# A change to a kernel

A Trainium2 kernel in raw Bass. Each change is traced through the code before it is run; then its result is given, and at the end why.

## The inputs

From the reference program:

~~~python
kernel_name = 'mk_macaron_d2_jaxref_r8_d2c130'
~~~

The reference program's inputs, by name, type and shape:

~~~text
L0_attn_x: float32 [8, 512, 128]
L0_attn_W_in: float32 [400, 128]
L0_attn_conv_w: float32 [384, 4]
L0_attn_conv_b: float32 [384]
L0_attn_A_param: float32 [16]
L0_attn_dt_bias: float32 [16]
L0_attn_W_out: float32 [128, 128]
L0_ffn_w_gate: float32 [8, 128]
L0_ffn_W1: float32 [8, 128, 512]
L0_ffn_b1: float32 [8, 512]
L0_ffn_W2: float32 [8, 512, 128]
L0_ffn_b2: float32 [8, 128]
L1_attn_W_q: float32 [128, 128]
L1_attn_W_k: float32 [128, 128]
L1_attn_W_v: float32 [128, 128]
L1_ffn_wqkv: float32 [2, 128, 1536]
L1_ffn_q_scale: float32 [2, 64]
L1_ffn_k_scale: float32 [2, 64]
L1_ffn_wo: float32 [2, 512, 128]
L1_ffn_ln_g: float32 [2, 128]
L1_ffn_ln_b: float32 [2, 128]
L1_ffn_w1: float32 [2, 128, 682]
L1_ffn_b1: float32 [2, 682]
L1_ffn_w2: float32 [2, 341, 128]
L1_ffn_b2: float32 [2, 128]
~~~

## The kernel

This version passes the check below. Parts that the changes do not touch are left out, as marked.

~~~python
import math
from contextlib import ExitStack
import numpy as np
import concourse.bass as bass
from concourse import mybir
F32 = mybir.dt.float32
F32R = mybir.dt.float32r
BF16 = mybir.dt.bfloat16
ALU = mybir.AluOpType
ACT = mybir.ActivationFunctionType
AX = mybir.AxisListType
P = 128
NB = 8
T = 512
TT = T // P
NE = 8
HC = 4
# ... lines 18 to 20 left out
WIN = 64
NW = T // WIN
HP = 4
NHD = 8
DH = 64
HID = 341
MC = 3
# ... lines 28 to 34 left out
GROUP = 4
# ... lines 36 to 40 left out
ROWS = NE * REGION + P
# ... lines 42 to 50 left out
START = 1
class Phase(ExitStack):
# ... lines 53 to 56 left out
    def sem(self, name):
        self.sems.append(self.nc.alloc_semaphore(name=name))
        return self.sems[-1]
# ... lines 60 to 62 left out
    def block(self):
        engines = (self.nc.tensor, self.nc.scalar, self.nc.vector, self.nc.gpsimd)
        for i, s in enumerate(self.sems):
            engines[i % len(engines)].sem_inc(s, START)
# ... lines 67 to 84 left out
def store_phase(nc, m, out):
    with Phase(nc) as c:
        xout = c.enter_context(nc.sbuf_tensor("out_tokens", [P, NB * TT, P], F32))
        turned = c.sem("out_turned")
        ready = c.sem("out_ready")
# ... lines 90 to 93 left out
        def _(pe):
            for b in range(NB):
                if b >= 2:
                    pe.wait_ge(ready, b - 1)
# ... lines 98 to 102 left out
        def _(act):
            for b in range(NB):
                act.wait_ge(turned, b + 1)
                act.activation(xout[:, b * TT:(b + 1) * TT, :].rearrange("p t d -> p (t d)"),
                               m.ps[:, b % 2, :], ACT.Copy).then_inc(ready, 1)
        @block.sync
        def _(sp):
            for b in range(NB):
                sp.wait_ge(ready, b + 1)
                sp.dma_start(dst[:, b * TT:(b + 1) * TT, :], xout[:, b * TT:(b + 1) * TT, :]).then_inc(written, 16)
            sp.wait_ge(written, 16 * NB)
class Norm:
    def __init__(self, nc, c, m, name, cb, vb, shift=False, switch=False, own=True):
# ... lines 116 to 119 left out
        sem = lambda n: c.sem(f"{name}_{n}")
        self.taken, self.centred, self.squared = sem("taken"), sem("centred"), sem("squared")
        self.varied, self.logged, self.scaled, self.normed = sem("varied"), sem("logged"), sem("scaled"), sem("normed")
        self.zeroed = sem("zeroed")
    def start(self, eng):
        if self.shift:
            eng.memset(self.xs[P // 2:, 0:1], 0.0).then_inc(self.zeroed, 1)
            eng.wait_ge(self.zeroed, START + 1)
    def take(self, eng, n, src, b, after=None):
# ... lines 129 to 164 left out
def moe_phase(nc, m, app, w, route, x_sorted, y_tokens, x_in_hbm, consts):
    XB, UB, GB, YB = 0, [1, 2], [3, 4], [5, 6]
    TURNS, LB, PB, CB, BACK = 4, (4, 7), (5, 6), 6, (7, 0)
    ROUND = RING * GROUP
    NR, ODD = NTILE // ROUND, NTILE % ROUND
    ahead = lambda q, upto: q % GROUP == 1 and (upto == ROUND or q // GROUP + 1 < upto // GROUP)
    PART = 2
    GROUPS = [(0, 1), (1, NH_SEQ), (NH_SEQ, NB)]
# ... lines 173 to 177 left out
    with Phase(nc) as c:
        name = f"moe{app}"
        sb = lambda n, s, d=F32: c.enter_context(nc.sbuf_tensor(f"{name}_{n}", s, d))
        sem = lambda n: c.sem(f"{name}_{n}")
# ... lines 182 to 189 left out
        x_turned, xh_done, split, up_done, biased = (sem(n) for n in ("x_turned", "xh_done", "split", "up_done", "biased"))
# ... lines 191 to 237 left out
        parts = [slice(e, e + PART) for e in range(0, NE, PART)]
        half_of = lambda t, e: t[e.start // (NE // 2)][:, e.start % (NE // 2):e.start % (NE // 2) + e.stop - e.start]
        raw1_of, raw2_of = lambda e: half_of(raw1, e), lambda e: half_of(raw2, e)
        by_tile = lambda lo, hi: slice(lo * TT, hi * TT)
# ... lines 242 to 246 left out
        def _(pe):
# ... lines 248 to 259 left out
            def score(b):
# ... lines 261 to 265 left out
                for t in range(TT):
                    at = (b * TT + t) * NE
                    mm = pe.matmul(m.ps[:, LB[i % len(LB)], at:at + NE], m.x[:, b * T + t * P:b * T + (t + 1) * P], w.gate_c[:],
# ... lines 269 to 283 left out
            def turn_x(i, k):
                pe.wait_ge(x_in[k % RING], START + 16 * GROUP * (i + k // RING + 1))
                pe.wait_ge(split, START + RING * i + k)
# ... lines 287 to 289 left out
            def up(i, q, e):
                if q % GROUP == 0:
                    pe.wait_ge(split, START + RING * i + q // GROUP + 1)
# ... lines 293 to 304 left out
            def down(i, q, e):
# ... lines 306 to 309 left out
                for k in range(HC):
                    at = lambda n: flat[:, bass.ds(e * (HC * 2 * P) + k * 2 * P, n)]
                    pe.matmul(bank[:, :2 * P], gh[:, q % 2, k, :], at(2 * P), start=k == 0, stop=False)
                    mm = pe.matmul(bank[:, :P], gl[:, q % 2, k, :], at(P), start=False, stop=k == HC - 1)
                mm.then_inc(down_done, 1)
            def round_of(i, first=False, upto=ROUND):
                es = held(nc, mybir.EngineType.PE, route.owner, ROUND * i, upto + GROUP, NE - 1)
                for q in range(upto):
                    up(i, q, es[q + GROUP])
                    if ahead(q, upto):
# ... lines 320 to 363 left out
            pe.wait_ge(split, START + NTILE // GROUP)
# ... lines 365 to 372 left out
        def _(act):
# ... lines 374 to 378 left out
            def deviations(b):
                act.wait_ge(meaned, START + b + 1)
                for t in range(TT):
                    at = b * TT + t
                    sq = act.activation(squares[b % NH_SEQ][:, t, :], source(b)[:, t, :], ACT.Square, bias=nmean[:, at:at + 1],
                                        accum_out=spread[:, at:at + 1])
                sq.then_inc(squared, 1)
            def scales(i):
                at = by_tile(*GROUPS[i])
                act.wait_ge(squared, START + GROUPS[i][1])
                act.activation(spread_log[:, at], spread[:, at], ACT.Ln, bias=m.eps[:, 0:1], scale=1.0 / P).then_inc(logged, 1)
                act.wait_ge(logged, START + i + 1)
                act.activation(rstd[:, at], spread_log[:, at], ACT.Exp, scale=-0.5).then_inc(deviated, 1)
# ... lines 392 to 403 left out
            if first:
# ... lines 405 to 410 left out
                act.dma_start(m.before[:], consts["before"]).then_inc(rest_in, 16)
# ... lines 412 to 452 left out
            def round_of(i, first=False, upto=ROUND):
                for q in range(upto):
                    if ahead(q, upto):
# ... lines 456 to 476 left out
        def _(dve):
# ... lines 478 to 483 left out
            def means(b):
                at = by_tile(b, b + 1)
# ... lines 486 to 489 left out
                step(dve.tensor_reduce(sums[:, at], source(b), AX.X, ALU.add))
                dve.tensor_scalar(nmean[:, at], sums[:, at], -1.0 / P, None, ALU.mult).then_inc(meaned, 1)
# ... lines 492 to 502 left out
            def select(i):
                lo, hi = GROUPS[i]
                n = (hi - lo) * TT
                z, v, r, at = gap[:, by_tile(lo, hi), :], vote[:, :n, :], rest[:, :n, :], marked_at[:, :n]
# ... lines 507 to 510 left out
                step(dve.tensor_reduce(at, v, AX.X, ALU.max))
                step(dve.tensor_tensor(won[:, 0], v, wide(at), ALU.is_equal))
# ... lines 513 to 516 left out
                step(dve.tensor_reduce(at, v, AX.X, ALU.max))
                step(dve.tensor_tensor(won[:, 1], v, wide(at), ALU.is_equal))
# ... lines 519 to 532 left out
            def norms(b):
                for t in range(TT):
                    at = b * TT + t
                    xn = dve.tensor_scalar(route.xt[:, 0, b, t, :P], source(b)[:, t, :], nmean[:, at:at + 1], rstd[:, at:at + 1],
                                           ALU.add, ALU.mult)
                xn.then_inc(normed, 1)
            def positions(i):
                lo, hi = GROUPS[i]
                at, filled_to = by_tile(lo, hi), base[:, 0, :]
# ... lines 542 to 546 left out
                step(dve.tensor_tensor(got[:, :, :n, :], picked[:, :, at, :], pos[:, :n, :].unsqueeze(1).to_broadcast([P, TOP, n, NE]),
# ... lines 548 to 559 left out
            def tables():
                flat = lambda t: t[:].rearrange("o h e -> o (h e)")
                tile_no = m.steps[0:1, CAP // P:CAP // P + LATE]
                def sum_to(lo, hi):
                    n = hi - lo
                    step(dve.tensor_tensor(prior[:, lo:hi], m.before[0:1].unsqueeze(1).to_broadcast([1, n, NE, NE]),
# ... lines 566 to 593 left out
                step(dve.tensor_copy(route.rows[:, GROUP:GROUP + EARLY], row[:, 0, :EARLY]), False)
                step(dve.tensor_copy(route.rows[:, GROUP + EARLY:], row[:, 1, :]), False)
# ... lines 596 to 609 left out
            step(dve.memset(route.rows[:, :GROUP], 0), False)
# ... lines 611 to 652 left out
            def keep_x(i, k):
                dve.wait_ge(xh_done, START + RING * i + k + 1)
                dve.tensor_copy(goal[:, bass.ds(ROUND * i + GROUP * k, GROUP)], xs[:, k % RING, :, P]).then_inc(aimed, 1)
                dve.tensor_tensor(xl[:, k % 2, :, :].rearrange("p t d -> p (t d)"), m.ps[:, XB, :],
                                  xh[:, k % 2, :, :].rearrange("p t d -> p (t d)"), ALU.subtract).then_inc(split, 1)
# ... lines 658 to 672 left out
            def round_of(i, first=False, upto=ROUND):
                es = held(nc, mybir.EngineType.DVE, route.owner, ROUND * i, upto + GROUP, NE - 1)
                for q in range(upto):
# ... lines 676 to 678 left out
                    if ahead(q, upto):
# ... lines 680 to 748 left out
        def _(sp):
            def load(n, at):
# ... lines 751 to 756 left out
                for t in range(GROUP):
                    sp.dma_start(xs[:, n % RING, t, :], x_sorted[bass.ds(at[t], P), :]).then_inc(x_in[n % RING], 16)
            def rows_of(n):
                return held(nc, mybir.EngineType.SP, route.rows, GROUP * (n + 1), GROUP, ROWS - P)
# ... lines 761 to 767 left out
            if first:
# ... lines 769 to 771 left out
                for i, e in enumerate(parts):
                    sp.dma_start(raw1_of(e), consts["L0_ffn_W1"][e].rearrange("e d h -> d e h")).then_inc(w1_in[i], 16)
                    for k in range(e.start, e.stop):
                        sp.dma_start(raw2_of(slice(k, k + 1))[:, 0, :, :], consts["L0_ffn_W2"][k].rearrange("(k p) d -> p k d", p=P)).then_inc(w2_in[i], 16)
# ... lines 776 to 780 left out
            at = held(nc, mybir.EngineType.SP, tails, 0, NE, ROWS - P)
            for e in range(NE):
                sp.dma_start(x_sorted[bass.ds(at[e], P), :], m.blank[:]).then_inc(m.tail_out, 16)
# ... lines 784 to 793 left out
def moe_route(nc, c):
# ... lines 795 to 797 left out
    route.owner, route.rows = sb("owner", [1, NTILE + GROUP], mybir.dt.int32), sb("rows", [1, NTILE + GROUP], mybir.dt.int32)
# ... lines 799 to 810 left out
def ssm_phase(nc, m, ins, route):
    with Phase(nc) as c:
        sb = lambda n, s, d=F32: c.enter_context(nc.sbuf_tensor(f"ssm_{n}", s, d))
        sem = lambda n: c.sem(f"ssm_{n}")
# ... lines 815 to 838 left out
        ins_in, zeroed, stepped, conved = sem("ins_in"), sem("zeroed"), sem("stepped"), sem("conv_in")
# ... lines 840 to 849 left out
        def _(sp):
            for t, n in LOADS:
                sp.dma_start(t[:], ins[n]).then_inc(ins_in, 16)
            sp.wait_ge(zeroed, START + 1)
# ... lines 854 to 858 left out
        def _(pool):
            pool.memset(w_dt[:], 0.0).then_inc(zeroed, 1)
            pool.memset(raw[:, :, 0:3], 0.0).then_inc(zeroed, 1)
# ... lines 862 to 928 left out
        def _(act):
# ... lines 930 to 948 left out
            act.wait_ge(zeroed, START + 2)
# ... lines 950 to 965 left out
        def _(dve):
# ... lines 967 to 1022 left out
            dve.sem_inc(cx_done, 1)
# ... lines 1024 to 1080 left out
def gated_weights(nc, c, m):
    ws = []
    sb = lambda n, s, d=F32: c.enter_context(nc.sbuf_tensor(n, s, d))
    m.both_bf, m.masks = sb("both_bf", [P, P], BF16), sb("masks_bf", [P, 2, T], BF16)
    m.tiny, m.unscale = sb("tiny", [P, 1]), sb("unscale", [P, 2])
    for l in range(2):
# ... lines 1087 to 1092 left out
        w.tables = sb(f"tables{l}", [P, TT, 4, DH])
        ws.append(w)
    return ws
def gated_setup_phase(nc, m, ws, ins):
    WAYS, WB = 3, 0
    with Phase(nc) as c:
        sb = lambda n, s, d=F32: c.enter_context(nc.sbuf_tensor(f"last_{n}", s, d))
        sem = lambda n: c.sem(f"last_{n}")
# ... lines 1101 to 1103 left out
        scales, lnw, b1 = sb("qk_scales", [P, 2, 4, DH]), sb("ln_w", [P, 2, 2]), sb("b1_raw", [P, 2, 2 * MC])
# ... lines 1105 to 1110 left out
        def _(sp):
# ... lines 1112 to 1119 left out
            sp.dma_start(raw_masks[:], ins["masks"]).then_inc(extras_in, 16)
# ... lines 1121 to 1128 left out
        def _(pool):
            def weights(l):
# ... lines 1131 to 1135 left out
                pool.tensor_copy(m.masks[:], raw_masks[:])
                pool.wait_ge(rest_in, START + REST)
                pool.tensor_tensor(w.tables[:], w.tables[:], scales[:, l, :, :].unsqueeze(1).to_broadcast([P, TT, 4, DH]),
# ... lines 1139 to 1145 left out
        def _(dve):
# ... lines 1147 to 1154 left out
            for k in range(2):
                for r in range(2):
                    rows = slice(r * WIN, (r + 1) * WIN)
                    dve.tensor_copy(m.both_bf[rows, k * WIN:(k + 1) * WIN], m.ident[rows, rows])
# ... lines 1159 to 1168 left out
            dve.tensor_tensor(w.tables[:], w.tables[:], scales[:, 0, :, :].unsqueeze(1).to_broadcast([P, TT, 4, DH]), ALU.mult).then_inc(steps[0], 1)
# ... lines 1170 to 1175 left out
            split_weights(dve, [(raw1, w.w1h[:], w.w1l[:])], steps[0], done + 2)
        @block.tensor
        def _(pe):
            def bias(l):
                pe.wait_ge(rest_in, START + REST)
                pe.wait_ge(cleared, START + 1)
                pe.wait_ge(raw_in[l], START + 32)
                for i in range(2 * MC):
                    lo = (i // MC) * HID + (i % MC) * MW
                    n = min(MW, HID - (i % MC) * MW)
                    at = l * 2 * MC + i
                    mm = pe.matmul(m.ps[:n, WB, at:at + 1], raw1s[:, l, lo:lo + n], lnw[:, l, 1:2], start=True, stop=True)
                mm.then_inc(biased, 1)
            for lo in range(0, NB, WAYS):
                for b in range(lo, min(lo + WAYS, NB)):
                    lns[b % WAYS].centre(pe, b // WAYS, m.x[:, b * T:(b + 1) * T])
                for b in range(lo, min(lo + WAYS, NB)):
                    lns[b % WAYS].variance(pe, b // WAYS)
            bias(0)
            bias(1)
        @block.scalar
        def _(act):
            act.preload_act_table_set(EXP_LN)
            for lo in range(0, NB, WAYS):
                for b in range(lo, min(lo + WAYS, NB)):
                    lns[b % WAYS].square(act, b // WAYS)
                for b in range(lo, min(lo + WAYS, NB)):
                    lns[b % WAYS].scale(act, b // WAYS)
def macaron_phase(nc, m, app, ws, route):
    A, K, S, O, V, F, G = 0, 1, 2, 4, 5, 6, 7
    NT = T // P
    NI = 2 * NB
    NU = NI * NT
    H2 = 2
    width = [MW, MW, HID - 2 * MW]
    PV_BASE = START + NT
    live = lambda k: not isinstance(k, int) or 0 <= k < NU
    there = lambda j: not isinstance(j, int) or 0 <= j < NI
    with Phase(nc) as c:
        name = f"mac{app}"
        sb = lambda n, s, d=F32: c.enter_context(nc.sbuf_tensor(f"{name}_{n}", s, d))
        sem = lambda n: c.sem(f"{name}_{n}")
        hs = sb("hs", [P, T])
        hh, hl = sb("hh", [P, T], F32R), sb("hl", [P, T], F32R)
        spare = route.pool
        turned = spare[:, :4 * T].rearrange("q (i k t) -> q i k t", i=2, k=2)
        sums, squares = (spare[:, i * T:(i + 2) * T].rearrange("q (k t) -> q k t", k=2) for i in (4, 6))
        ss, rn, rc = sb("ss", [P, 2, NHD]), sb("rn", [P, 2, NHD]), sb("rc", [P, 2, NHD])
        qkn = sb("qkn", [P, 2, 2, T])
        qt, kt = sb("qt", [P, HP, P]), sb("kt", [P, HP, WIN + T])
        v, v_even = sb("v", [P, NT, NHD, DH]), sb("v_even", [P, NT, NHD, DH])
        probs, nmax = sb("probs", [P, H2, HP, P]), sb("nmax", [P, H2, HP])
        psum, prec = sb("psum", [P, H2, HP]), sb("prec", [P, H2, HP])
        pts, ot = sb("pts", [P, H2, T]), sb("ot", [P, HP, P])
        fs, fq, fr, fn = sb("fs", [P, T]), sb("fq", [P, T]), sb("fr", [P, T]), sb("fn", [P, T])
        fh, fl = sb("fh", [P, T], F32R), sb("fl", [P, T], F32R)
        gate = sb("gate", [P, MC, T])
        prod = spare[:, 8 * T:(8 + MC) * T].rearrange("q (i t) -> q i t", i=MC)
        zeroed, blanked = sem("zeroed"), sem("blanked")
        taken, hi_done, split = sem("taken"), sem("hi_done"), sem("split")
        qk_projected, v_projected = sem("qk_projected"), sem("v_projected")
# ... lines 1237 to 1243 stand in the diff
        pv_done, ot_kept, y_done, u_done, v_kept = sem("pv_done"), sem("ot_kept"), sem("y_done"), sem("u_done"), sem("v_kept")
        v_copied = [sem(f"v_copied{t}") for t in range(NT)]
        f_taken, f_centred, f_squared, f_varied = sem("f_taken"), sem("f_centred"), sem("f_squared"), sem("f_varied")
        f_logged, f_scaled, f_normed, f_upped, f_split = sem("f_logged"), sem("f_scaled"), sem("f_normed"), sem("f_upped"), sem("f_split")
        up_done, gelued, gated, down_done, f_added, x_done = (
            sem("up_done"), sem("gelued"), sem("gated"), sem("down_done"), sem("f_added"), sem("x_done"))
        block = c.block()
        V_MOVES = [16 if t == 0 else 32 for t in range(NT)]
        layer = lambda j, lay: j // NB if isinstance(j, int) else lay
        start_of = lambda j, lay: (j - NB * layer(j, lay)) * T
        @block.tensor
        def _(pe):
            def project(k, j, t, lay, which):
                if not live(k):
                    return
                w = ws[layer(j, lay)]
                cols = slice(t * P, (t + 1) * P)
                x = hh[:, cols], hl[:, cols]
                if which == 2:
                    pe.wait_ge(v_kept, START + k)
                    if t == 2 and there(j - 2):
                        pe.wait_ge(gelued, START + MC * (j - 1))
                    mm3(pe, m.ps[:, V, :], x, (w.h[:, 2, :], w.l[:, 2, :])).then_inc(v_projected, 1)
                    return
                if which == 1 and t % 2 == 0:
                    pe.wait_ge(split, START + 2 * j + t // 2 + 1)
                if isinstance(k, int) and k == 1:
                    pe.wait_ge(rotated, START + 1)
                if live(k - 2):
                    pe.wait_ge((qt_kept, kt_kept)[which], START + k - 1)
                mm3(pe, m.ps[:, A + which, :], x, (w.h[:, which, :], w.l[:, which, :])).then_inc(qk_projected, 1)
            def turn_qk(k, t):
                if not live(k):
                    return
                if live(k + 1):
                    pe.wait_ge(rotated, START + k + 2)
                pe.wait_ge(normed, START + k + 1)
                for which, kept, done in ((1, kt_kept, k_turned), (0, qt_kept, q_turned)):
                    if not live(k + 1):
                        pe.wait_ge(kept, START + k)
                    for p in range(HP):
                        tr = pe.transpose(m.ps[:, A + which, p * P:(p + 1) * P], qkn[:, t % 2, which, p * P:(p + 1) * P], m.ident[:])
                    tr.then_inc(done, 1)
# ... lines 1287 to 1301 stand in the diff
                        pe.matmul(m.ps[:WIN, S + r, :], m.both_bf[rows, :WIN], m.masks[rows, 1, :], start=False, stop=True,
                                  skip_group_check=True)
                for p in range(HP):
                    for k in range(2):
                        for r in range(H2):
                            rows = slice(DH * r, DH * r + DH)
                            lo = t * P + k * WIN
                            mm = pe.matmul(m.ps[k * WIN:(k + 1) * WIN, S + r, p * P:(p + 1) * P],
                                           qt[rows, p, k * WIN:(k + 1) * WIN], kt[rows, p, lo:lo + 2 * WIN],
                                           start=False, stop=True, skip_group_check=True)
                mm.then_inc(sim_done, 1)
            def turn_probs(n, r):
                if not live(n):
                    return
                pe.wait_ge(shared[r], START + n + 1)
                for p in range(HP):
                    tr = pe.transpose(m.ps[:, S + r, p * P:(p + 1) * P], probs[:, r, p, :], m.ident[:])
                tr.then_inc(pt_done[r], 1)
            def values(k, j, t):
                if not live(k):
                    return
                pe.wait_ge(v_kept, START + k + 1)
                pe.wait_ge(v_copied[t], START + V_MOVES[t] * (j + 1))
                pe.wait_ge(u_done, START + k)
                for r in range(H2):
                    pe.wait_ge(pt_kept[r], START + k + 1)
                for p in range(HP):
                    for half in range(2):
                        for r in range(H2):
                            cols = slice(p * P + half * WIN, p * P + (half + 1) * WIN)
                            mm = pe.matmul(m.ps[r * DH:(r + 1) * DH, O, cols], (v_even, v)[half][:, t, H2 * p + r, :],
                                           pts[:, r, cols], start=True, stop=True)
                mm.then_inc(pv_done, 1)
            def output(k, j, lay):
                if not live(k):
                    return
                wo = ws[layer(j, lay)].wo
                pe.wait_ge(ot_kept, START + k + 1)
                for p in range(HP):
                    mm = pe.matmul(m.ps[:, O, :P], wo[:, p, :], ot[:, p, :], start=(p == 0), stop=(p == HP - 1))
                mm.then_inc(y_done, 1)
            def centre(j):
                if not there(j):
                    return
                pe.wait_ge(f_taken, START + 2 * (j + 1))
                if there(j - 1):
                    pe.wait_ge(gated, START + MC * (j - 1) + 2)
                pe.matmul(m.ps[:, F, :], m.center[:], fs[:], start=True, stop=True).then_inc(f_centred, 1)
            def variance(j):
                if not there(j):
                    return
                pe.wait_ge(f_squared, START + j + 1)
                pe.wait_ge(gated, START + MC * j)
                pe.matmul(m.ps[:, G, :], m.mean_of[:], fq[:], start=True, stop=True).then_inc(f_varied, 1)
            def up(j, lay, part, i, bank, sem_, count):
                if not there(j):
                    return
                w = ws[layer(j, lay)]
                pe.wait_ge(f_split, START + j + 1)
                pe.wait_ge(sem_, START + count)
                cols = slice(part * HID + i * MW, part * HID + i * MW + width[i])
                mm3(pe, m.ps[:width[i], bank, :], (w.w1h[:, cols], w.w1l[:, cols]), (fh[:], fl[:])).then_inc(up_done, 1)
            def down(j, lay):
                if not there(j):
                    return
                w = ws[layer(j, lay)]
                pe.wait_ge(gated, START + MC * (j + 1))
                if there(j + 1):
                    pe.wait_ge(f_logged, START + j + 2)
                for i in range(MC):
                    mm = pe.matmul(m.ps[:, G, :], w.w2[:width[i], i, :], prod[:width[i], i, :], start=(i == 0), stop=(i == MC - 1))
                mm.then_inc(down_done, 1)
            def item(i, lay=None):
                for t in range(NT):
                    n = i * NT + t
# ... lines 1377 to 1395 stand in the diff
                    if t == 3:
                        up(i - 1, lay, 0, 1, G, gelued, MC * (i - 1) + 2)
                    turn_probs(n, 0)
                    output(n - 1, before[0], lay)
                    if t == 2:
                        up(i - 1, lay, 1, 0, F, f_normed, i)
                        up(i - 1, lay, 1, 1, G, f_added, i - 1)
                        up(i - 1, lay, 1, 2, V, v_kept, min(n + 4, NU) if isinstance(n, int) else n + 4)
            pe.sem_inc(pv_done, PV_BASE - START)
            for i in range(-1, 2):
                item(i)
            with pe.Fori(2, NB - 2) as i:
                item(i, 0)
            for i in range(NB - 2, NB + 2):
                item(i)
            with pe.Fori(NB + 2, NI - 2) as i:
                item(i, 1)
            for i in range(NI - 2, NI + 2):
                item(i)
        @block.scalar
        def _(act):
            def square(k):
                if not live(k):
                    return
                act.wait_ge(qk_projected, START + 2 * k + 2)
                act.wait_ge(ss_done, START + k)
                act.activation(squares[:], m.ps[:, A:A + 2, :], ACT.Square).then_inc(squared, 1)
            def scale(k):
                if not live(k):
                    return
                act.wait_ge(ss_done, START + k + 1)
                act.wait_ge(clipped, START + k)
                act.activation(rn[:], ss[:], ACT.Ln, bias=m.tiny[:, 0:1], scale=SS_SCALE).then_inc(ss_logged, 1)
                act.wait_ge(ss_logged, START + k + 1)
                act.activation(rn[:], rn[:], ACT.Exp, scale=-0.5, bias=m.unscale[:, 1:2]).then_inc(rn_done, 1)
            def keep_v(k, j, t):
                if not live(k):
                    return
                act.wait_ge(v_projected, START + k + 1)
                if live(k - NT):
                    act.wait_ge(pv_done, PV_BASE + k - NT + 1)
                    last, at = (j, t - 3) if t == 3 else (j - 1, t + 1)
                    act.wait_ge(v_copied[at], START + V_MOVES[at] * (last + 1))
                act.activation(v[:, t, :, :].rearrange("q h d -> q (h d)"), m.ps[:, V, :], ACT.Copy).then_inc(v_kept, 1)
            def keep_kt(k, t):
                if not live(k):
                    return
                act.wait_ge(k_turned, START + k + 1)
                if live(k - 3):
                    act.wait_ge(sim_done, START + k - 2)
                act.activation(kt[:, :, WIN + t * P:WIN + (t + 1) * P], m.ps[:, K, :].rearrange("q (p k) -> q p k", k=P),
                               ACT.Copy).then_inc(kt_kept, 1)
            def exps(k, r):
                if not live(k):
                    return
                act.wait_ge(maxed[r], START + k + 1)
                act.wait_ge(recip[r], START + k)
                for p in range(HP):
                    e = act.activation(probs[:, r, p, :], m.ps[:, S + r, p * P:(p + 1) * P], ACT.Exp,
                                       bias=nmax[:, r, p:p + 1], accum_out=psum[:, r, p:p + 1])
                e.then_inc(exped[r], 1)
            def keep_turned(k, r):
                if not live(k):
                    return
                act.wait_ge(pt_done[r], START + k + 1)
                act.wait_ge(pv_done, PV_BASE + k)
                act.activation(pts[:, r, :], m.ps[:, S + r, :], ACT.Copy).then_inc(pt_kept[r], 1)
            def f_square(j):
                if not there(j):
                    return
                act.wait_ge(f_centred, START + j + 1)
                act.wait_ge(f_varied, START + j)
                act.activation(fq[:], m.ps[:, F, :], ACT.Square).then_inc(f_squared, 1)
            def f_log(j):
                if not there(j):
                    return
                act.wait_ge(f_varied, START + j + 1)
                act.wait_ge(f_normed, START + j)
                act.activation(fr[:], m.ps[:, G, :], ACT.Ln, bias=m.eps[:, 0:1]).then_inc(f_logged, 1)
            def f_scale(j):
                if not there(j):
                    return
                act.wait_ge(f_logged, START + j + 1)
                act.activation(fr[:], fr[:], ACT.Exp, scale=-0.5).then_inc(f_scaled, 1)
            def gelu(j, lay, i):
                if not there(j):
                    return
                w = ws[layer(j, lay)]
                act.wait_ge(up_done, START + 2 * MC * j + i + 1)
                act.wait_ge(gated, START + MC * j)
                act.activation(gate[:width[i], i, :], m.ps[:width[i], (F, G, V)[i], :], ACT.Gelu,
                               bias=w.bias[:width[i], MC + i:MC + i + 1]).then_inc(gelued, 1)
            def item(i, lay=None):
                for t in range(NT):
                    n = i * NT + t
                    ahead = (i + (t + 3) // NT, (t + 3) % NT)
                    exps(n, 0)
                    if t == 1:
                        f_square(i - 1)
                    scale(n + 2)
                    square(n + 3)
                    if t == 2 and there(i - 1):
                        act.preload_act_table_set(GELU)
                    keep_turned(n, 1)
                    keep_turned(n, 0)
                    if t == 1:
                        f_log(i - 1)
                    keep_v(n + 3, *ahead)
                    if t == 1:
                        f_scale(i - 1)
                    if t == 2:
                        for k in range(MC):
# ... lines 1508 to 1515 stand in the diff
            with act.Fori(2, NB - 2) as i:
                item(i, 0)
            for i in range(NB - 2, NB + 2):
                item(i)
            with act.Fori(NB + 2, NI - 2) as i:
                item(i, 1)
            for i in range(NI - 2, NI + 2):
                item(i)
        @block.vector
        def _(dve):
            def rotate(k, j, t, lay):
                if not live(k):
                    return
                w = ws[layer(j, lay)]
                dve.wait_ge(squared, START + k + 1)
                dve.wait_ge(added, START + k)
                for i in range(2):
                    q = m.ps[:, A:A + 2, :].rearrange("q k (h s j) -> q k h s j", s=2, j=DH // 2)
                    table = w.tables[:, t, i::2, :].rearrange("q k (s j) -> q k s j", s=2)
                    turn = dve.tensor_tensor(turned[:, i, :, :].rearrange("q k (h s j) -> q k h s j", s=2, j=DH // 2),
                                             q[:, :, :, ::-1, :] if i else q,
                                             table.unsqueeze(2).to_broadcast([P, 2, NHD, 2, DH // 2]), ALU.mult)
                turn.then_inc(rotated, 1)
            def norms(k):
                if not live(k):
                    return
                dve.wait_ge(squared, START + k + 1)
                dve.wait_ge(ss_logged, START + k)
                dve.tensor_reduce(ss[:], squares[:].rearrange("q k (h d) -> q k h d", d=DH), AX.X, ALU.add).then_inc(ss_done, 1)
            def clip(k):
                if not live(k):
                    return
                dve.wait_ge(rn_done, START + k + 1)
                dve.wait_ge(normed, START + k)
                dve.tensor_scalar(rc[:], rn[:], 1e12, None, ALU.min).then_inc(clipped, 1)
            def keep_qt(k):
                if not live(k):
                    return
                dve.wait_ge(q_turned, START + k + 1)
                dve.wait_ge(sim_done, START + k)
                dve.tensor_copy(qt[:].rearrange("q p k -> q (p k)"), m.ps[:, A, :]).then_inc(qt_kept, 1)
            def maxima(k, r):
                if not live(k):
                    return
                dve.wait_ge(sim_done, START + k + 1)
                dve.tensor_reduce(nmax[:, r, :], m.ps[:, S + r, :].rearrange("q (p k) -> q p k", k=P), AX.X, ALU.max,
                                  negate=True).then_inc(maxed[r], 1)
            def reciprocals(k, r):
                if not live(k):
                    return
                dve.wait_ge(exped[r], START + k + 1)
                dve.wait_ge(shared[r], START + k)
                dve.reciprocal(prec[:, r, :], psum[:, r, :]).then_inc(recip[r], 1)
            def keep_out(k):
                if not live(k):
                    return
                dve.wait_ge(pv_done, PV_BASE + k + 1)
                dve.wait_ge(y_done, START + k)
                dve.tensor_copy(ot[:].rearrange("q p k -> q (p k)"), m.ps[:, O, :]).then_inc(ot_kept, 1)
            def add_out(k, j, t, lay):
# ... lines 1576 to 1607 left out
                dve.wait_ge(down_done, START + j + 1)
                dve.scalar_tensor_tensor(out=m.u[:, cols], in0=m.ps[:, G, :], scalar=ws[l].b2[:, 0:1], in1=m.u[:, cols],
                                         op0=ALU.add, op1=ALU.add).then_inc(f_added, 1)
                if l == 1:
                    dve.wait_ge(f_added, START + j + 1)
                    dve.scalar_tensor_tensor(out=m.x[:, cols], in0=m.u[:, cols], scalar=0.5, in1=m.x[:, cols],
                                             op0=ALU.mult, op1=ALU.add).then_inc(x_done, 1)
            def item(i, lay=None):
                for t in range(NT):
                    n = i * NT + t
                    before = (i, t - 1) if t else (i - 1, NT - 1)
                    ahead = (i + (t + 3) // NT, (t + 3) % NT)
                    maxima(n, 0)
                    keep_qt(n + 1)
                    norms(n + 2)
                    reciprocals(n, 1)
                    if t == 0:
                        product(i - 2, lay, 2)
                    if t == 1:
                        product(i - 2, lay, 1)
                    if t == 2:
                        f_norm(i - 1)
                    if t == 3:
                        product(i - 1, lay, 0)
                    reciprocals(n, 0)
                    if t == 2:
                        f_upper(i - 1)
                        f_add(i - 2, lay)
                    keep_out(n - 1)
                    clip(n + 2)
                    rotate(n + 3, *ahead, lay)
                    add_out(n - 1, *before, lay)
                    maxima(n + 1, 1)
            dve.memset(v_even[:P // 2, 0, :, :], 0.0).then_inc(zeroed, 1)
            dve.memset(kt[:, :, :WIN], 0.0).then_inc(zeroed, 1)
            for i in range(-1, 2):
                item(i)
            with dve.Fori(2, NB - 2) as i:
                item(i, 0)
            for i in range(NB - 2, NB + 2):
                item(i)
            with dve.Fori(NB + 2, NI - 2) as i:
                item(i, 1)
            for i in range(NI - 2, NI + 2):
                item(i)
        @block.gpsimd
        def _(pool):
            def shifted(dst, sem_, j, lay):
                cols = start_of(j, lay)
                pool.tensor_copy(dst[:P // 2, :], m.u[:P // 2, bass.ds(cols, T)]).then_inc(sem_, 1)
                pool.tensor_copy(dst[P // 2:, 1:], m.u[P // 2:, bass.ds(cols, T - 1)]).then_inc(sem_, 1)
            def take(j, lay):
                if not there(j):
                    return
                pool.wait_ge(split, START + 2 * j)
                if layer(j, lay) == 1:
                    pool.wait_ge(f_added, START + j - NB + 1)
                shifted(hs, taken, j, lay)
                pool.wait_ge(taken, START + 2 * (j + 1))
            def await_upper(j, s):
                if not there(j):
                    return
                pool.wait_ge(taken, START + 2 * (j + 1))
                if there(j - 1):
                    pool.wait_ge(v_projected, START + NT * (j - 1) + 2 * (s + 1))
            def upper(j, s):
                if not there(j):
                    return
                cols = slice(s * H2 * P, (s + 1) * H2 * P)
                pool.tensor_copy(hh[:, cols], hs[:, cols]).then_inc(hi_done, 1)
            def lower(j, s):
                if not there(j):
                    return
                cols = slice(s * H2 * P, (s + 1) * H2 * P)
                pool.wait_ge(hi_done, START + 2 * j + s + 1)
                pool.tensor_tensor(hl[:, cols], hs[:, cols], hh[:, cols], ALU.subtract).then_inc(split, 1)
            def f_lower(j):
                if not there(j):
                    return
                pool.wait_ge(f_upped, START + j + 1)
                pool.wait_ge(f_normed, START + j + 1)
                pool.tensor_tensor(fl[:], fn[:], fh[:], ALU.subtract).then_inc(f_split, 1)
            def f_take(j, lay):
                if not there(j):
                    return
                pool.wait_ge(u_done, START + NT * (j + 1))
                pool.wait_ge(f_centred, START + j)
                shifted(fs, f_taken, j, lay)
                pool.wait_ge(f_taken, START + 2 * (j + 1))
            def add(k):
                if not live(k):
                    return
                pool.wait_ge(rotated, START + k + 1)
                pool.wait_ge(normed, START + k)
                pool.tensor_tensor(sums[:], turned[:, 0, :, :], turned[:, 1, :, :], ALU.add).then_inc(added, 1)
            def norm(k, t):
                if not live(k):
                    return
                pool.wait_ge(clipped, START + k + 1)
                pool.wait_ge(added, START + k + 1)
                if live(k - 2):
                    pool.wait_ge(q_turned, START + k - 1)
                    pool.wait_ge(k_turned, START + k - 1)
                pool.tensor_tensor(qkn[:, t % 2, :, :].rearrange("q k (h d) -> q k h d", d=DH),
                                   sums[:].rearrange("q k (h d) -> q k h d", d=DH),
                                   rc[:].unsqueeze(3).to_broadcast([P, 2, NHD, DH]), ALU.mult).then_inc(normed, 1)
            def share(k, r):
                if not live(k):
                    return
                pool.wait_ge(recip[r], START + k + 1)
                pool.tensor_tensor(probs[:, r, :, :], probs[:, r, :, :], prec[:, r, :].unsqueeze(2).to_broadcast([P, HP, P]),
                                   ALU.mult).then_inc(shared[r], 1)
            def settle(n):
                if live(n):
                    pool.wait_ge(shared[0], START + n + 1)
                if live(n + 2):
                    pool.wait_ge(added, START + n + 3)
                    pool.wait_ge(normed, START + n + 3)
            def item(i, lay=None):
                for t in range(NT):
                    n = i * NT + t
                    if t == 2:
                        upper(i + 1, 1)
                    share(n, 1)
                    if t == 3:
                        await_upper(i + 2, 0)
                    share(n, 0)
                    if t == 0:
                        lower(i + 1, 0)
# ... lines 1737 to 1741 left out
                    norm(n + 2, (t + 2) % NT)
                    if t == 0 and there(i - 1):
                        settle(n)
                        if there(i + 1):
                            pool.wait_ge(split, START + 2 * (i + 1) + 1)
# ... lines 1747 to 1769 left out
        def _(sp):
            def even(j, t):
                k = j * NT + t
                sp.wait_ge(v_kept, START + k + 1)
                sp.wait_ge(pv_done, PV_BASE + k - NT + 1)
# ... lines 1775 to 1777 left out
            sp.wait_ge(zeroed, START + 2)
            with sp.Fori(0, NI) as j:
                for t in range(NT):
                    even(j, t)
            for t in range(NT):
                sp.wait_ge(v_copied[t], START + V_MOVES[t] * NI)
def global_phase(nc, m, ins):
    with Phase(nc) as c:
        sb = lambda n, s, d=F32: c.enter_context(nc.sbuf_tensor(f"glob_{n}", s, d))
        sem = lambda n: c.sem(f"glob_{n}")
# ... lines 1788 to 1794 left out
        w_in, steps, hi_done, split, projected = sem("w_in"), sem("steps"), sem("hi_done"), sem("split"), sem("projected")
# ... lines 1796 to 1798 left out
        Q, K, V, SS = 2, 3, 4, 5
# ... lines 1800 to 1809 left out
        def _(pe):
# ... lines 1811 to 1813 left out
            with pe.Fori(0, NB) as b:
                ln.variance(pe, b + 1)
                pe.wait_ge(split, START + b + 1)
# ... lines 1817 to 1855 left out
        def _(dve):
            def halves(n):
# ... lines 1858 to 1861 left out
                dve.tensor_tensor(xl[:], ln.out[:], xh[:], ALU.subtract).then_inc(split, 1)
# ... lines 1863 to 1867 left out
            with dve.Fori(0, NB) as b:
                dve.wait_ge(split, START + b + 1)
# ... lines 1870 to 1887 left out
def constants():
# ... lines 1889 to 1897 left out
    k["before"] = np.tile((e[None, :] < e[:, None]).astype(np.float32), (P, 1, 1))
# ... lines 1899 to 1912 left out
    q, key = np.arange(WIN)[:, None], np.arange(2 * WIN)[None, :]
    later = np.where((key <= q + WIN) & (key >= q), 0.0, MASKED)
    first = np.where((key >= q) & (key < WIN), MASKED, 0.0)
    k["masks"] = np.tile(np.stack([later, first], 1), (P // WIN, 1, HP)).astype(np.float32)
    f32 = np.float32
    half = np.arange(0, DH, 2, dtype=f32)
    inv = (1.0 / (f32(10000.0) ** (half / f32(DH)))).astype(f32)
    t = np.arange(T, dtype=f32)
    freqs = (t[:, None] * inv[None, :]).astype(f32)
    base = (half + f32(0.4 * DH)) / f32(1.4 * DH)
    power = (t - T // 2) / f32(WIN // 2)
# ... lines 1924 to 1929 left out
    k["rotary"] = np.ascontiguousarray(np.stack(tab, 1).reshape(TT, P, 4, DH).transpose(1, 0, 2, 3).astype(f32))
    return k
def build(nc, ins, out):
    with ExitStack() as c:
# ... lines 1934 to 1937 left out
        m.eps, m.before = sb("eps", [P, 1]), sb("before", [P, NE, NE])
        m.ps = c.enter_context(nc.psum_tensor("banks", [P, 8, T], F32))
# ... lines 1940 to 1962 left out
def arrays(inp):
# ... lines 1964 to 1980 left out
    other = np.roll(np.arange(DH), DH // 2)
# ... lines 1982 to 1992 left out
USED = ["L0_attn_x", "L0_ffn_W1", "L0_ffn_W2", "gate_t", "b1_flat", "b2_flat", "before", "base0", "steps", "ids", "order", "low", "ident", "center",
        "ssm_w_in", "ssm_w_dt", "ssm_w_dtx", "ssm_w_out", "ssm_conv_w", "ssm_conv_b", "ssm_a", "ssm_dt_b",
        "spread_p", "gather_p", "spread_h", "chunk_mask", "masks", "rotary", "b2_gated", "qk_scales", "ln_w", "b1_gated", "qkv_global",
# ... lines 1996 to 2008 left out
~~~

## The check

Each version is built for the chip and then run in the instruction-level simulator with its race detector on. The run must end, and the outputs must be finite and agree with the reference within bounds. A version can fail by a data race, a semaphore race, a deadlock, NaN or inf, wrong values, a read of memory that it has not written, or a refusal by the build. The simulator fills memory that was never written with NaN and refuses most reads of bytes that still belong to an earlier tile.

## Change 1, to the kernel above

~~~diff
--- before.py
+++ after.py
@@ -1237,7 +1237,7 @@
         rotated, squared, added = sem("rotated"), sem("squared"), sem("added")
         ss_done, ss_logged, rn_done, clipped, normed = sem("ss_done"), sem("ss_logged"), sem("rn_done"), sem("clipped"), sem("normed")
         q_turned, k_turned, qt_kept, kt_kept = sem("q_turned"), sem("k_turned"), sem("qt_kept"), sem("kt_kept")
-        sim_done, maxed = sem("sim_done"), [sem(f"maxed{r}") for r in range(H2)]
+        ready, sim_done, maxed = sem("ready"), sem("sim_done"), [sem(f"maxed{r}") for r in range(H2)]
         exped, recip = [sem(f"exped{r}") for r in range(H2)], [sem(f"recip{r}") for r in range(H2)]
         shared = [sem(f"shared{r}") for r in range(H2)]
         pt_done, pt_kept = [sem(f"pt_done{r}") for r in range(H2)], [sem(f"pt_kept{r}") for r in range(H2)]
@@ -1287,15 +1287,18 @@
             def sims(n, t):
                 if not live(n):
                     return
+                pe.wait_ge(zeroed, START + 2)
                 if live(n - 1):
                     for r in range(H2):
                         pe.wait_ge(pt_kept[r], START + n)
                 pe.wait_ge(qt_kept, START + n + 1)
                 pe.wait_ge(kt_kept, START + n + 1)
-                pe.wait_ge(zeroed, START + 2)
-                for r in range(H2):
-                    rows = slice(DH * r, DH * r + DH)
-                    pe.matmul(m.ps[:, S + r, :], m.both_bf[rows, :], m.masks[rows, 0, :], start=True, stop=True)
+                if t == 0:
+                    pe.sem_inc(ready, 1)
+                for k in range(2):
+                    for r in range(H2):
+                        rows, at = slice(DH * r, DH * r + DH), slice(k * WIN, (k + 1) * WIN)
+                        pe.matmul(m.ps[at, S + r, :], m.both_bf[rows, at], m.masks[rows, 0, :], start=True, stop=True)
                 if t == 0:
                     for r in range(H2):
                         rows = slice(DH * r, DH * r + DH)
@@ -1377,19 +1380,19 @@
                     before = (i, t - 1) if t else (i - 1, NT - 1)
                     ahead = (i + (t + 3) // NT, (t + 3) % NT)
                     sims(n, t)
+                    values(n - 1, *before)
                     turn_qk(n + 1, (t + 1) % NT)
                     if t == 0:
                         up(i - 2, lay, 0, 2, F, gated, MC * (i - 2) + 1)
                     if t == 2:
                         down(i - 2, lay)
-                    values(n - 1, *before)
-                    project(n + 3, *ahead, lay, 1)
+                    project(n + 3, *ahead, lay, 2)
                     if t == 1:
                         centre(i - 1)
                     if t == 3:
                         up(i - 1, lay, 0, 0, F, gelued, MC * (i - 1) + 1)
+                    project(n + 3, *ahead, lay, 1)
                     project(n + 3, *ahead, lay, 0)
-                    project(n + 3, *ahead, lay, 2)
                     turn_probs(n, 1)
                     if t == 1:
                         variance(i - 1)
@@ -1508,8 +1511,8 @@
                             gelu(i - 1, lay, k)
                         if there(i - 1):
                             act.preload_act_table_set(EXP_LN)
+                    exps(n + 1, 1)
                     keep_kt(n + 2, (t + 2) % NT)
-                    exps(n + 1, 1)
             act.preload_act_table_set(EXP_LN)
             for i in range(-1, 2):
                 item(i)
~~~

### Trace

1. Hunks in order.
 - Semaphore list: adds `ready` to each macaron phase.
 - `sims`: moves the `zeroed` wait to the top, adds `pe.sem_inc(ready, 1)` at t == 0, and splits the mask matmul into two 64-partition halves per bank S+r.
 - PE `item`: `values(n - 1)` moves ahead of `turn_qk`, `up` and `down`. The projections now run in the order which = 2, 1, 0 instead of 1, 0, 2; they read hh/hl and write V, K and A.
 - ACT `item`: swaps `exps(n + 1, 1)` and `keep_kt(n + 2)`.

2. Is `ready` harmful? The phase holds about 57 semaphores, against the 256 on the core, of which some are reserved. The name becomes `mac{app}_ready`. No printed line waits on it, so no wait can be met wrongly. Line 67 onward of `block` (how START is ordered) is left out.

3. Mask matmul halves. `both_bf[rows, at]` is a 64x64 identity, because `both_bf[rows, k*WIN:(k+1)*WIN]` was copied from `m.ident[rows, rows]`. The output at partitions 64k..64k+63 therefore equals masks row q, as before. The start=True clear covers one bank and the quadrants written (the Trainium skill's PSUM page), so k=1 clears only partitions 64-127 and leaves k=0 intact. Row tile r always pairs with bank S+r, so two row tiles never share a bank here. The later start=False matmuls find every bit set. Values are unchanged.

4. `zeroed` wait moved up: DVE issues both memsets before its first item, so START+2 arrives, and the wait still precedes the kt read.

5. `values(n-1)` earlier: can it block? It needs pt_kept START+n (already awaited in `sims(n)`), v_kept START+n, v_copied, and u_done START+n-1. The last comes from the DVE item n-1 chain (y_done n-1 from PE item n-1). At t=2 `down(i-2)` now follows it, but `f_add(i-2)` sits in DVE item t=2, later than the u_done needed. At t=0, `up(i-2,0,2)` feeds `product(i-2,lay,2)` in DVE item n, again later. No cycle appears.

6. ACT swap: `exps(n+1,1)` needs maxed[1] n+2, from DVE `maxima(n+1,1)`, which needs sim_done n+2 from PE `sims(n+1)`. That needs kt_kept START+n+2, i.e. `keep_kt(n+1)`, in ACT item n-1. The swapped `keep_kt(n+2)` is not needed by it. DVE item n reaches that maxima without anything from `keep_kt(n+2)`: `rotate(n+3)` needs only squared. No cycle.

7. Bank V with the projection earlier: `project(...,2)` keeps v_kept START+k and, for ahead t=2, gelued START+MC*(j-1). ACT gelus sit in item t=2, before PE t=3 needs them. `up(i-1,1,2,V)` waits v_kept n+4, and that projection is still issued earlier in the same item. Fine.

8. Overwrite of hh: of PE's work, `await_upper` waits only on v_projected, which no longer implies the K and Q reads finished. In steady state `share(n,1)` waits recip[1], hence sim_done n+1, and matmuls complete in order, so the item n-1 projections are done. For j=1 in the prologue the upper call is left out (1737-1741, 1747-1769), so this stays undecided.

9. First use of hh/hl: which wait protects it? The only split wait on PE is `if which == 1 and t % 2 == 0: pe.wait_ge(split, START + 2 * j + t // 2 + 1)`. The which == 2 branch returns above it. First live trip: i=-1, t=1, n=-3, ahead=(0,0), k=0. Before it on PE, `sims(-3)`, `values(-4)`, `turn_qk(-2)` and, at t=0, `up` all return. `project(0,0,0,lay,2)` waits only v_kept START+0, met by the starting value, then `mm3` reads hh[:, 0:128] and hl[:, 0:128]. Pool writes these in `upper(0,0)` and `lower(0,0)` after `take`; on PE their `split` increment is awaited only by the following which == 1 calls. Nothing orders the write before the read.

10. Middle trip: n=4i+1, k=4(i+1), tile 0 of item i+1, needs split START+2(i+1)+1. Again which == 2 runs first, with v_kept START+k only. For ahead t=2 (item t=3) the gelued wait concerns gelus of item i-1, not pool's `lower(i+1,1)`. v_kept START+k comes from ACT copies of earlier tiles, which say nothing about this split. The last item repeats it. At odd tiles the preceding even which == 1 wait covers the pair.

11. Weighing: the missing order at k=0 holds on every schedule. The PE read conflicts with Pool's unordered hh/hl write, a data race. The same read may show as unwritten or stale bytes (G) or NaN if the memory check speaks before the race detector. Forecast: a data race on hh/hl at the first V projection.

Verdict before the run: it fails with a data race (chance of passing: 3 in 100).

### Result

The version read memory that it had not written, or went out of bounds.

~~~text
RuntimeError: Attempt to read data for sbuf tensor mac0_hh (id: 175) accessed memory that's potentially conflicting with
  - last_ln0_sq (line 117, 
~~~

## Trying a fix

Step 9 found it: `mac0_hh` (id 175) is the tensor read by the first V projection before `split`; line 117 belongs to the earlier `last_ln0_sq`, where the message is cut. Step 8 shows the matching slip: `v_projected` no longer covers the K and Q reads.

~~~diff
--- before.py
+++ after.py
@@ -1261,4 +1261,6 @@
                 x = hh[:, cols], hl[:, cols]
                 if which == 2:
+                    if t % 2 == 0:
+                        pe.wait_ge(split, START + 2 * j + t // 2 + 1)
                     pe.wait_ge(v_kept, START + k)
                     if t == 2 and there(j - 2):
@@ -1266,6 +1268,4 @@
                     mm3(pe, m.ps[:, V, :], x, (w.h[:, 2, :], w.l[:, 2, :])).then_inc(v_projected, 1)
                     return
-                if which == 1 and t % 2 == 0:
-                    pe.wait_ge(split, START + 2 * j + t // 2 + 1)
                 if isinstance(k, int) and k == 1:
                     pe.wait_ge(rotated, START + 1)
@@ -1673,5 +1673,5 @@
                 pool.wait_ge(taken, START + 2 * (j + 1))
                 if there(j - 1):
-                    pool.wait_ge(v_projected, START + NT * (j - 1) + 2 * (s + 1))
+                    pool.wait_ge(qk_projected, START + 2 * NT * (j - 1) + 4 * (s + 1))
             def upper(j, s):
                 if not there(j):
~~~

V is now the first reader and waits for `split` in the place where K waited before the change; K and Q follow in PE order. Two `qk_projected` increments per tile make the doubled Pool count name the last Q projection, after every read of that half. Neither wait asks for work later than the original order did, so a deadlock is unlikely. Left-out Pool lines and faults masked by the early stop remain the risk. Chance of passing: 86 in 100.

The patched version passed the check.

The run confirms that the first reads of `hh` and `hl` now come after `split`; the patched version was not run on a chip. The patch cures the fault and keeps the order V, K, Q. It gives up only the early start of V ahead of that wait. The `qk_projected` hunk was not tested alone, so its need and its effect are not proven by this run. The printed code shows no further place to mend.

## Why change 1 failed

The rule that decides the case is the check's own: the simulator refuses most reads of bytes that still belong to an earlier tile, and this matmul's read of `hh` is one of them. Before the change the K call came first and carried the wait for `split`, and V and Q followed it on the PE queue. V also came last, so its count told Pool that K and Q had finished reading.

A chip would be harmed too (not run): the Trainium skill's architecture page says engines synchronise only through semaphores, and here none orders Pool's write before the PE read. V could be computed from stale bytes.

The trace in hindsight. Step 9 found the cause. Step 10 looked only at the V call's own waits in the middle trips: at t = 1, `turn_qk(n + 1)` has by then waited for `normed` START + n + 2, and Pool issues that `norm(n + 1)` after `lower(i + 1, 0)`, so the printed code does not show the same exposure there as at k = 0.

Step 11 chose the wrong class: it forecast a data race, with unwritten or stale bytes as an aside, on the assumption that the race detector would speak first. Step 9 already showed PE waiting on nothing at k = 0, while Pool must complete `shifted(hs, taken, j, lay)` before it copies into `hh`. The read therefore likely comes before any write, in an SBUF region reused between phases, and the check refuses that by itself.

Step 6 says "`rotate(n+3)` needs only squared". The code also has `dve.wait_ge(added, START + k)`. With k = n+3, that leads to `add(n+2)`, `norm(n+1)` and the turns of tile n-1, none needing `keep_kt(n+2)`, so its conclusion stands.

Step 8 rightly doubted `await_upper` for j = 1. With s = 0 the old count START + 2 covers V of tiles 0 and 1 and, by queue order, K and Q of tile 0, but not K and Q of tile 1. The patched version waits for `qk_projected` START + 4 there, which covers K and Q of both tiles. The call that then writes `hh` for j = 1 is in left-out lines.

To carry over. When the projections that share an operand are reordered, check that the new first reader still comes after a wait for the producer, and that the overwrite comes after the new last reader, through its own wait or through another that implies it. If the first trip reads before any write in reused SBUF, expect the stale-memory check rather than the race detector.
